# A change to a kernel

A Trainium2 kernel in raw Bass. Each change is traced through the code before it is run; then its result is given, and at the end why.

## The inputs

From the reference program:

~~~python
kernel_name = 'mk_vit_tower_cls_d1_tok_img512_r4_7e84dc'
~~~

The reference program's inputs, by name, type and shape:

~~~text
x: float32 [16, 96, 96, 3]
cls_tok: float32 [1, 1, 128]
L0_tok_conv_w: float32 [16, 16, 15, 128]
L0_tok_conv_b: float32 [128]
L0_tok_gamma: float32 [128]
L0_tok_beta: float32 [128]
L0_tok_dense_w: float32 [128, 128]
L0_tok_dense_b: float32 [128]
L0_attn_Wqkv: float32 [384, 128]
L0_attn_gamma: float32 [384]
L0_attn_beta: float32 [384]
L0_attn_Wproj: float32 [128, 128]
L0_attn_bproj: float32 [128]
L0_ffn_router_w: float32 [128, 8]
L0_ffn_w1: float32 [8, 128, 512]
L0_ffn_b1: float32 [8, 512]
L0_ffn_w2: float32 [8, 512, 128]
L0_ffn_b2: float32 [8, 128]
L0_ffn_gamma: float32 [8, 128]
L0_ffn_beta: float32 [8, 128]
~~~

## The kernel

This version passes the check below. Parts that the changes do not touch are left out, as marked.

~~~python
from contextlib import ExitStack
import numpy as np
import concourse.bass as bass
# ... lines 4 to 9 stand in the diff
B, IMG, CH, PATCH, D = 16, 96, 3, 16, 128
SIDE = IMG // PATCH
NP = SIDE * SIDE
NT = NP + 1
TOK = B * NT
PTOK = B * NP
TILES = -(-TOK // 128)
PAD = TILES * 128
HEADS, HD = 8, 16
E, F = 8, 512
FT = F // 128
BANK = 512
CUTS = ((0, BANK), (BANK, TOK))
PCUTS = ((0, BANK), (BANK, PTOK))
XROW = (IMG + 2) * CH
# ... lines 25 to 27 left out
V_B1, V_B2, V_CONVB, V_TG, V_TB, V_DENSEB, V_AG, V_AB, V_BPROJ, V_CLS, NV = 0, 32, 40, 41, 42, 43, 44, 47, 50, 51, 52
C_ID, C_CENTRE, C_NOT_LAST, C_NOT_FIRST, C_EVEN, C_ODD, C_RANK, C_TOP, C_BOTTOM, C_EPS, C_KEEP, CN = \
# ... lines 30 to 49 left out
        self.eng, self.sem, self.n = eng, sem, 0
# ... lines 51 to 55 left out
    def then(self, ins):
        self.mark(ins)
        self.wait()
def vit_layer(nc, consts, x, cls_tok, conv_w, conv_b, tok_g, tok_b, dense_w, dense_b, wqkv, attn_g, attn_b,
              wproj, bproj, router_w, w1, b1, w2, b2, ffn_g, ffn_b, out):
    with ExitStack() as ctx:
        def sb(name, shape, dt=F32):
            return ctx.enter_context(nc.sbuf_tensor(name, shape, dt))
        def sem(name):
            return ctx.enter_context(nc.semaphore(name))
        cst = sb("cst", [128, CN])
        ident = cst[:, C_ID:C_ID + 128]
# ... lines 68 to 70 left out
        ones = sb("ones", [128, 1])
        twos = sb("twos", [128, 128])
# ... lines 73 to 87 stand in the diff
        ysb = sb("ysb", [128, PTOK])
        sq = sb("sq", [128, PAD])
# ... lines 90 to 94 left out
        r_h = sb("r_h", [128, TILES])
        diag = sb("diag", [128, TILES, 128])
        h0 = sb("h0", [128, 2, PTOK])
        h1 = sb("h1", [128, PTOK])
        H = sb("H", [128, B, NT])
        Hc = sb("Hc", [128, B, NT])
        wt = sb("wt", [128, 4, D])
# ... lines 102 to 125 stand in the diff
        rw = sb("rw", [128, E])
        L = sb("L", [128, TILES, E])
        g = [sb(f"g{i}", [128, TILES, E]) for i in range(7)]
        gs = sb("gs", [128, 6, TILES])
        W8 = sb("W8", [128, TILES, E])
# ... lines 131 to 142 stand in the diff
        ssq = sb("ssq", [128, TILES])
# ... lines 144 to 153 stand in the diff
        s_halo_rows = sem("s_halo_rows")
        s_w = [sem(f"s_shift{i}") for i in range(5)]
        s_whalo, s_wt, s_dw, s_rw, s_w1, s_w2, s_gb = (sem(n) for n in
                                                      ("s_whalo", "s_wt", "s_dw", "s_rw", "s_w1", "s_w2", "s_gb"))
        pads = sem("pads")
        wpads = sem("wpads")
# ... lines 160 to 162 left out
        xt_ps, xt_act, xt_dve = sem("xt_ps"), sem("xt_act"), sem("xt_dve")
        small_ps, small_sb = sem("small_ps"), sem("small_sb")
        wk_ok, conv_ps, y_ok, sq_ok = sem("wk_ok"), sem("conv_ps"), sem("y_ok"), sem("sq_ok")
        dense_ok = sem("dense_ok")
# ... lines 167 to 173 stand in the diff
                                                    ("vt_ps", "vt_sb", "sc_ps", "sc_sb", "av_ps", "os_ok"))
        proj_ps, h2_ok, x3_ok = sem("proj_ps"), sem("h2_ok"), sem("x3_ok")
        h2t_ps, lg_ps, lg_sb, gap, gexp, gate_ok, wT_ps, wT_sb = (sem(n) for n in (
            "h2t_ps", "lg_ps", "lg_sb", "gap", "gexp", "gate_ok", "wT_ps", "wT_sb"))
        w2m_ok, w1_slot, w2_slot, b1_slot, out_ok, z_last = sem("w2m_ok"), sem("b1_slot"), sem("z_last"), sem("w1_slot"), sem("w2_slot"), sem("out_ok")
        g_ps, relu_ok, mm2_done, ysum_ok, turn_ps, ssq_ok, froot, z_ok, acc_ok, fch, ffac = (sem(n) for n in (
            "g_ps", "relu_ok", "mm2_done", "ysum_ok", "turn_ps", "ssq_ok", "froot", "z_ok", "acc_ok", "fch", "ffac"))
        beta_ps, beta_sb, s_out = sem("beta_ps"), sem("beta_sb"), sem("s_out")
        dve_own, pool_own, act_own = sem("dve_own"), sem("pool_own"), sem("act_own")
        def gather(copy, k):
            m, c = k // 3, k % 3
            pix = xin[:, 1 + 8 * m:9 + 8 * m, CH:CH + IMG * CH].rearrange("p r (j w c) -> p j r w c", w=PATCH, c=CH)
            return copy(own_px[:, k, :, :].rearrange("p j (r w) -> p j r w", w=PATCH), pix[:, :, :, :, c])
# ... lines 187 to 198 stand in the diff
            sp.wait_ge(wpads, 4)
            for s, step in ((0, 0), (1, 1), (2, -1), (3, PATCH), (4, -PATCH)):
# ... lines 201 to 207 left out
                                      wq[lo:hi, cols]).then_inc(s_w[s], 16)
            nc.sync.dma_start(wt[:, 0:3, :], wqkv.rearrange("(k p) c -> p k c", p=128)).then_inc(s_wt, 16)
# ... lines 210 to 220 stand in the diff
                n = min(128, TOK - 128 * t)
                nc.sync.dma_start(rows[128 * t:128 * t + n, :], acc[0:n, t, :]).then_inc(s_out, 16)
# ... lines 223 to 240 stand in the diff
                           (V_AG, attn_g.rearrange("(k d) -> k d", d=D)), (V_AB, attn_b.rearrange("(k d) -> k d", d=D)),
# ... lines 242 to 248 stand in the diff
            for side, col in ((0, 0), (1, PATCH + 1)):
                for c in range(CH):
# ... lines 251 to 255 left out
            for side, row, mask in ((2, 0, C_TOP), (3, PATCH + 1, C_BOTTOM)):
                for c in range(CH):
                    nc.gpsimd.tensor_scalar(
                        halo[:, :, c, side, :],
                        xw[:, row, 1:IMG + 1, c].rearrange("p (j w) -> p j w", w=PATCH),
                        cst[0:96, mask:mask + 1], None, ALU.mult).then_inc(halo_ok, 1)
            pool.wait_ge(small_sb, 2)
# ... lines 263 to 290 stand in the diff
            pe.wait_ge(s_vec, 160)
            nc.tensor.transpose(PS[:, 4, 0:NV], vec[0:NV, :], ident[0:NV, 0:NV]).then_inc(small_ps, 1)
            def turn(k, half):
# ... lines 294 to 296 left out
                for j in range(3):
                    pj = 3 * half + j
                    if k < 6:
                        pix, rows = own_px[:, k, pj, :], 128
# ... lines 301 to 316 left out
            for k in range(8):
# ... lines 318 to 330 left out
                rows = 128 if k < 7 else 64
                for n, (a, b) in enumerate(PCUTS):
                    mm = nc.tensor.matmul(PS[:, 6 + n, 0:b - a], wkc[0:rows, k, :], XT[0:rows, k, a:b],
                                          start=(k == 0), stop=(k == 7))
            mm.then_inc(conv_ps, 1)
            def squares(n, bank):
                pe.wait_ge(sq_ok, n)
                for t in range(TILES):
# ... lines 339 to 346 stand in the diff
            pe.wait_ge(dense_ok, 2)
            for v in range(2):
                for n, (a, b) in enumerate(PCUTS):
                    mm = nc.tensor.matmul(PS[:, 2 * v + n, 0:b - a], dwg[:, v, :], ysb[:, a:b], start=True, stop=True)
                mm.then_inc(t_ps, 1)
            squares(1, 6)
            pe.wait_ge(small_sb, 5)
# ... lines 354 to 360 stand in the diff
                    for part in range(3):
                        mm = nc.tensor.matmul(PS[:, bank + n, 0:b - a], wpart[:, part, which, :], xs[:, a:b],
                                              start=(part == 0), stop=(part == 2))
                mm.then_inc(qkv_ps, 1)
            def scores(rnd, banks):
                for p in range(4):
                    pr = 4 * rnd + p
                    for half in range(2):
                        col = NT * (2 * pr + half)
                        for hp in range(4):
                            mm = nc.tensor.matmul(
# ... lines 372 to 409 left out
            for t in range(TILES):
                n = min(128, TOK - 128 * t)
                mm = nc.tensor.transpose(tile5(6, t, n), H[:, :, :].rearrange("p b n -> p (b n)")[:, 128 * t:128 * t + n], ident)
            mm.then_inc(h2t_ps, 1)
            pe.wait_ge(x3_ok, 1)
            pe.wait_ge(s_rw, 16)
            for t in range(TILES):
                mm = nc.tensor.matmul(PS[:, 0, 16 + E * t:16 + E * t + E], X3[:, 128 * t:128 * t + 128], rw[:, :], start=True, stop=True)
# ... lines 418 to 433 stand in the diff
                mm.then_inc(turn_ps, 1)
            def window(e, slot, begin=False, end=False):
                for f in range(FT):
                    pe.wait_ge(relu_ok, e * FT + (f + 1))
                    if f < 2:
# ... lines 439 to 455 stand in the diff
            with pe.Fori(0, E // 2 - 1) as i:
                window(i * 2 + 1, 1)
                window(i * 2 + 2, 0)
            window(E - 1, 1, end=True)
            pe.wait_ge(gate_ok, 1)
            for t in range(TILES):
                mm = nc.tensor.transpose(tile5(0, t, E), W8[:, t, :], ident)
            mm.then_inc(wT_ps, 1)
            pe.wait_ge(ysum_ok, E)
            pe.wait_ge(z_ok, E)
# ... lines 466 to 468 left out
            for t in range(TILES):
                mm = nc.tensor.matmul(tile5(2, t), wT[:, 128 * t:128 * t + 128], fb[:, :], start=True, stop=True)
            mm.then_inc(beta_ps, 1)
        @block.scalar
        def _(act):
# ... lines 474 to 491 left out
            nc.scalar.copy(wtT[:, 0:4, :], PS[:, 5, :].rearrange("p (k c) -> p k c", k=4)).then_inc(small_sb, 1)
            act.wait_ge(small_ps, 4)
            nc.scalar.activation(c0[:, 0:1], PS[:, 4, 200:201], ACT.Identity,
# ... lines 495 to 500 stand in the diff
            act.wait_ge(h_ok, 2)
            nc.scalar.activation(sq[:, 0:PTOK], wide(6, PTOK), ACT.Square, bias=vecC[:, V_CONVB:V_CONVB + 1]).then_inc(sq_ok, 1)
# ... lines 503 to 511 left out
            nc.scalar.activation(Hc[:, :, 1:NT], h1[:, :].rearrange("p (b n) -> p b n", b=B), ACT.Identity,
                                 bias=c0[:, 1:2]).then_inc(h_ok, 1)
            act.wait_ge(h_ok, 3)
            nc.scalar.activation(sq[:, 0:TOK], Hc[:, :, :].rearrange("p b n -> p (b n)"), ACT.Square).then_inc(sq_ok, 1)
            root(2)
# ... lines 517 to 547 stand in the diff
                    nc.scalar.activation(junk[:, t, :], tile5(6, t), ACT.Square,
                                         accum_out=ssq[:, t:t + 1]).then_inc(ssq_ok, 1)
# ... lines 550 to 566 stand in the diff
            window(E - 1, 1, end=True)
            act.wait_ge(wT_ps, 1)
            nc.scalar.copy(wT[:, :], wide(0, PAD)[0:E, :]).then_inc(wT_sb, 1)
            statistics(E - 1)
# ... lines 571 to 576 stand in the diff
            dve.wait_ge(s_cst, 16)
            nc.vector.tensor_copy(identb[:, :], ident).then_inc(tails, 1)
# ... lines 579 to 582 left out
            def evacuate(k):
                rows = 128 if k < 7 else 64
# ... lines 585 to 619 left out
            own.then(nc.vector.tensor_scalar(nmean8[:, 0:1], mean8[:, 0:1], 1.0 / D, None, ALU.mult))
            nc.vector.tensor_scalar(dwg[:, 1, :], dwg[:, 0, :], nmean8[:, 0:1], None, ALU.subtract).then_inc(dense_ok, 2)
# ... lines 622 to 638 stand in the diff
                dve.wait_ge(root_ok, n)
                own.then(nc.vector.reciprocal(r_a[:, :], r_s[:, :]))
# ... lines 641 to 648 stand in the diff
            nc.vector.tensor_tensor(h1[:, :], wide(4, PTOK), h0[:, 1, :], ALU.mult).then_inc(h0_ok, 1)
            nc.vector.tensor_tensor(ysb[:, :], wide(4, PTOK), h0[:, 0, :], ALU.mult).then_inc(h0_ok, 1)
# ... lines 651 to 677 left out
            for n, which in enumerate((1, 0, 2)):
# ... lines 679 to 684 left out
                else:
                    nc.vector.tensor_scalar(kvs[:, which // 2, 0:TOK], pre2[:, which, :], RNE, None,
                                            ALU.subtract).then_inc(spike_ok, 1)
            for rnd in range(2):
# ... lines 689 to 694 stand in the diff
                for half in range(2):
                    own.mark(nc.vector.tensor_scalar(av0[:, 2 * rnd + half, :, :], o[half][:, :, 0, :],
# ... lines 697 to 705 left out
            nc.vector.scalar_tensor_tensor(flat_c, wide(6, TOK), vecC[:, V_BPROJ:V_BPROJ + 1], flat_c, ALU.add,
                                           ALU.add).then_inc(h2_ok, 1)
            dve.wait_ge(proj_ps, 2)
            nc.vector.scalar_tensor_tensor(flat_h, wide(4, TOK), vecT[:, V_BPROJ:V_BPROJ + 1], flat_h, ALU.add,
                                           ALU.add).then_inc(h2_ok, 1)
# ... lines 711 to 716 stand in the diff
            nc.vector.tensor_copy(L[:, :, :], PS[:, 0, 16:16 + TILES * E].rearrange("p (t e) -> p t e", e=E)).then_inc(lg_sb, 1)
            dve.wait_ge(lg_sb, 1)
            rank = cst[:, C_RANK:C_RANK + E].unsqueeze(1).to_broadcast([128, TILES, E])
            def best(level, values, top, pick):
# ... lines 721 to 724 left out
                own.then(nc.vector.tensor_tensor(pick, g[1][:, :, :], bc(gs[:, 5, :]), ALU.is_equal))
            best(0, L[:, :, :], gs[:, 0, :], g[2][:, :, :])
# ... lines 727 to 748 stand in the diff
                nc.vector.reciprocal(f_s[:, 2, :], f_s[:, 0, :]).then_inc(fch, 1)
                dve.wait_ge(fch, e * 5 + 2)
                nc.vector.tensor_tensor(f_s[:, 3, :], f_s[:, 1, :], f_s[:, 2, :], ALU.mult).then_inc(fch, 1)
                dve.wait_ge(fch, e * 5 + 3)
                nc.vector.tensor_tensor(f_s[:, 4, :], f_s[:, 3, :], f_s[:, 0, :], ALU.add).then_inc(fch, 1)
# ... lines 754 to 790 stand in the diff
def kernel(**inputs):
# ... lines 792 to 802 left out
~~~

## The check

Each version is built for the chip and then run in the instruction-level simulator with its race detector on. The run must end, and the outputs must be finite and agree with the reference within bounds. A version can fail by a data race, a semaphore race, a deadlock, NaN or inf, wrong values, a read of memory that it has not written, or a refusal by the build. The simulator fills memory that was never written with NaN and refuses most reads of bytes that still belong to an earlier tile.

## Change 1, to the kernel above

~~~diff
--- before.py
+++ after.py
@@ -4,6 +4,7 @@
 from concourse import mybir
 F32 = mybir.dt.float32
 BF16 = mybir.dt.bfloat16
+F32R = mybir.dt.float32r
 ALU = mybir.AluOpType
 ACT = mybir.ActivationFunctionType
 AX = mybir.AxisListType
@@ -73,15 +74,6 @@
         vec = sb("vec", [64, 128])
         vecT = sb("vecT", [128, NV])
         vecC = sb("vecC", [128, NV])
-        xin = sb("xin", [96, PATCH + 2, XROW])
-        halo = sb("halo", [96, SIDE, CH, 4, PATCH])
-        own_px = sb("own_px", [96, 6, SIDE, 128])
-        XT = sb("XT", [128, 8, PTOK])
-        wsh = sb("wsh", [128, 5, 2, CH * D])
-        wk = sb("wk", [128, 8, D])
-        wkc = sb("wkc", [128, 8, D])
-        mean8 = sb("mean8", [128, 8])
-        nmean8 = sb("nmean8", [128, 8])
         dw = sb("dw", [128, D])
         dwg = sb("dwg", [128, 2, D])
         c0 = sb("c0", [128, 2])
@@ -102,24 +94,16 @@
         wtT = sb("wtT", [128, 5, D])
         wrem = sb("wrem", [128, 2, 5, D])
         wpart = sb("wpart", [128, 3, 5, D], BF16)
-        spk = sb("spk", [128, TOK])
-        spk2 = sb("spk2", [128, TOK])
         xs = sb("xs", [128, TOK], BF16)
         bnst = sb("bnst", [128, 3, 2, 6])
         bnmv = sb("bnmv", [128, 3, 2])
         bn_s = sb("bn_s", [128, 8, 3])
         bn_scale = sb("bn_scale", [128, 3])
         bn_shift = sb("bn_shift", [128, 3])
-        xt_room = XT[:, :, :].rearrange("p k n -> p (k n)")
-        wsh_room = wsh[:, :, :, :].rearrange("p s m n -> p (s m n)")
-        pre = xt_room[:, 0:3 * TOK].rearrange("p (k n) -> p k n", k=3)
-        pre2 = wsh_room[:, 0:3 * TOK].rearrange("p (k n) -> p k n", k=3)
         qe = sb("qe", [128, 2, TOK], BF16)
         kvs = sb("kvs", [128, 2, PAD], BF16)
         vtok = sb("vtok", [128, B // 2, D], BF16)
         A = sb("A", [128, 4, B // 2, 2 * NT], BF16)
-        av0 = sb("av0", [128, 4, 4, NT])
-        av = sb("av", [128, B, NT])
         av2 = sb("av2", [128, TOK])
         os_ = sb("os", [128, TOK], BF16)
         X3 = sb("X3", [128, PAD])
@@ -131,12 +115,6 @@
         wT = sb("wT", [E, PAD])
         fb = sb("fb", [E, D])
         gbc = sb("gbc", [128, E, D])
-        w1r = sb("w1r", [128, E, F])
-        w2r = sb("w2r", [128, E, FT, D])
-        w2m = sb("w2m", [128, E, FT])
-        w1s = sb("w1s", [128, 2, F])
-        w2s = sb("w2s", [128, 2, FT, D])
-        hs = xt_room[:, 3 * TOK:3 * TOK + FT * TOK].rearrange("p (f n) -> p f n", f=FT)
         ysum = sb("ysum", [128, PAD])
         junk = sb("junk", [128, TILES, 128], BF16)
         b1s = sb("b1s", [128, 2, FT])
@@ -144,10 +122,43 @@
         f_s = sb("f_s", [128, 6, TILES])
         frw = sb("frw", [128, TILES])
         z = sb("z", [128, TILES, D])
+        zg = sb("zg", [128, TILES, D])
         acc = sb("acc", [128, TILES, D])
+        with ExitStack() as scope:
+            def room(name, shape, dt=F32):
+                return scope.enter_context(nc.sbuf_tensor(name, shape, dt))
+            xin = room("xin", [96, PATCH + 2, XROW])
+            halo = room("halo", [96, SIDE, CH, 4, PATCH])
+            own_px = room("own_px", [96, 6, SIDE, 128])
+            XT = room("XT", [128, 8, PTOK])
+            wsh = room("wsh", [128, 5, 2, CH * D])
+            wk = room("wk", [128, 8, D])
+            wkc = room("wkc", [128, 8, D])
+            mean8 = room("mean8", [128, 8])
+            nmean8 = room("nmean8", [128, 8])
+        raw = sb("raw", [128, 2, E // 2, F])
+        parts = sb("parts", [128, E, 4, F], F32R)
+        slot_w = sb("slot_w", [128, 2, 4, F], F32R)
+        cen = sb("cen", [128, 2, F])
+        w2m = sb("w2m", [128, E, FT])
+        w2s = sb("w2s", [128, E, FT])
+        rel = sb("rel", [128, 2, TOK])
+        with ExitStack() as scope:
+            pre = scope.enter_context(nc.sbuf_tensor("pre", [128, 3, TOK], F32))
+            pre2 = scope.enter_context(nc.sbuf_tensor("pre2", [128, 3, TOK], F32))
+            spk = scope.enter_context(nc.sbuf_tensor("spk", [128, TOK], F32))
+            spk2 = scope.enter_context(nc.sbuf_tensor("spk2", [128, TOK], F32))
+            av0 = scope.enter_context(nc.sbuf_tensor("av0", [128, 4, 4, NT], F32))
+            av = scope.enter_context(nc.sbuf_tensor("av", [128, B, NT], F32))
+        hs = sb("hs", [128, 2, FT, TOK], F32R)
+        X3p = sb("X3p", [128, 2, TOK], F32R)
         PS = ctx.enter_context(nc.psum_tensor("PS", [128, 8, BANK], F32))
         def wide(bank, cols):
             return PS[:, bank:bank + 2, :].rearrange("p b n -> p (b n)")[:, 0:cols]
+        def halves(bank):
+            return PS[:, bank:bank + 2, 0:TOK // 2]
+        def in_halves(row):
+            return row.rearrange("p (h n) -> p h n", h=2)
         def tile5(bank, t, rows=128):
             return PS[0:rows, bank + t // 4, (t % 4) * 128:(t % 4) * 128 + 128]
         s_cst, s_x, s_vec = sem("s_cst"), [sem("s_x0"), sem("s_x1")], sem("s_vec")
@@ -167,7 +178,9 @@
         var_ps, v_ok, root_ok, diag_ok, bc_ps = sem("var_ps"), sem("v_ok"), sem("root_ok"), sem("diag_ok"), sem("bc_ps")
         t_ps, t_sb = sem("t_ps"), sem("t_sb")
         h0_ok, h_ok = sem("h0_ok"), sem("h_ok")
-        wparts_ok, xs_ok = sem("wparts_ok"), sem("xs_ok")
+        wcen_ok, wpart_ok, wrem_ok, xs_ok = sem("wcen_ok"), sem("wpart_ok"), sem("wrem_ok"), sem("xs_ok")
+        w1_high, w1_low, w2_cen, w2_high, w2_low = (sem(n) for n in ("w1_high", "w1_low", "w2_cen", "w2_high", "w2_low"))
+        x3p_ok, hi_ok, lo_dve, lo_pool, zg_ok = (sem(n) for n in ("x3p_ok", "hi_ok", "lo_dve", "lo_pool", "zg_ok"))
         qkv_ps, bn_var, bn_root, bn_ok, pre_ok, spike_ok = (sem(n) for n in
                                                             ("qkv_ps", "bn_var", "bn_root", "bn_ok", "pre_ok", "spike_ok"))
         vt_ps, vt_sb, sc_ps, sc_sb, av_ps, os_ok = (sem(n) for n in
@@ -187,12 +200,12 @@
         block = ctx.enter_context(nc.Block())
         @block.sync
         def _(sp):
-            nc.sync.dma_start(cst[:, :], consts).then_inc(s_cst, 16)
             bands = x.rearrange("b (i r) w c -> (b i) r (w c)", r=PATCH)
-            sp.wait_ge(pads, 3)
             for m in range(2):
                 nc.sync.dma_start(xin[:, 1 + 8 * m:9 + 8 * m, CH:CH + IMG * CH],
                                   bands[:, 8 * m:8 * m + 8, :]).then_inc(s_x[m], 16)
+            nc.sync.dma_start(cst[:, :], consts).then_inc(s_cst, 16)
+            sp.wait_ge(pads, 2)
             nc.sync.dma_start(xin[1:96, 0, CH:CH + IMG * CH], bands[0:95, PATCH - 1, :]).then_inc(s_halo_rows, 16)
             nc.sync.dma_start(xin[0:95, PATCH + 1, CH:CH + IMG * CH], bands[1:96, 0, :]).then_inc(s_halo_rows, 16)
             wq = conv_w.rearrange("i j c d -> (i j) (c d)")
@@ -210,11 +223,43 @@
             nc.sync.dma_start(wt[:, 3, :], wproj).then_inc(s_wt, 16)
             nc.sync.dma_start(dw[:, :], dense_w).then_inc(s_dw, 16)
             nc.sync.dma_start(rw[:, :], router_w).then_inc(s_rw, 16)
-            nc.sync.dma_start(w2r[:, :, :, :], w2.rearrange("e (f p) d -> p e f d", p=128)).then_inc(s_w2, 16)
-            nc.sync.dma_start(w1r[:, :, :], w1.rearrange("e p f -> p e f")).then_inc(s_w1, 16)
+            sides = (conv_w[:, 0, 3:6, :], conv_w[:, PATCH - 1, 6:9, :], conv_w[0, :, 9:12, :], conv_w[PATCH - 1, :, 12:15, :])
+            for s, w in enumerate(sides):
+                nc.sync.dma_start(wk[16 * s:16 * s + 16, 6:8, :], w[:, 0:3:2, :]).then_inc(s_whalo, 16)
+                nc.sync.dma_start(wk[64 + 16 * s:80 + 16 * s, 6, :], w[:, 1, :]).then_inc(s_whalo, 16)
             nc.sync.dma_start(gbc[:, :, :].rearrange("p e d -> p (e d)"),
                               ffn_g.rearrange("e d -> (e d)").partition_broadcast(128)).then_inc(s_gb, 16)
             nc.sync.dma_start(fb[:, :], ffn_b).then_inc(s_gb, 16)
+            for half in range(2):
+                if half:
+                    sp.wait_ge(w1_low, E // 2)
+                    sp.wait_ge(w2_cen, E // 2)
+                else:
+                    sp.wait_ge(xt_ps, 16)
+                four = slice(half * E // 2, (half + 1) * E // 2)
+                nc.sync.dma_start(raw[:, 1, :, :].rearrange("p e (f d) -> p e f d", d=D),
+                                  w2[four].rearrange("e (f p) d -> p e f d", p=128)).then_inc(s_w2, 16)
+                nc.sync.dma_start(raw[:, 0, :, :], w1[four].rearrange("e p f -> p e f")).then_inc(s_w1, 16)
+            def fill(e, slot):
+                one = e if isinstance(e, int) else bass.ds(e, 1)
+                src = parts[:, e, :, :] if isinstance(e, int) else parts[:, bass.ds(e, 1), :, :].rearrange("p o k f -> p (o k) f")
+                nc.sync.dma_start(slot_w[:, slot, 0:2, :].bitcast(F32), src[:, 0:2, :].bitcast(F32)).then_inc(w1_slot, 16)
+                nc.sync.dma_start(slot_w[:, slot, 2:4, :].bitcast(F32), src[:, 2:4, :].bitcast(F32)).then_inc(w2_slot, 16)
+                nc.sync.dma_start(b1s[:, slot, :], vecT[:, bass.ds(e * FT + V_B1, FT)]).then_inc(b1_slot, 16)
+            for e in range(2):
+                sp.wait_ge(w1_low, e + 1)
+                sp.wait_ge(w1_high, e + 1)
+                sp.wait_ge(w2_low, e + 1)
+                sp.wait_ge(w2_high, e + 1)
+                fill(e, e)
+            sp.wait_ge(w1_low, E)
+            sp.wait_ge(w1_high, E)
+            sp.wait_ge(w2_low, E)
+            sp.wait_ge(w2_high, E)
+            with sp.Fori(0, E // 2 - 1) as i:
+                for slot in range(2):
+                    sp.wait_ge(mm2_done, i * (2 * FT) + (slot + 1) * FT)
+                    fill(i * 2 + (slot + 2), slot)
             rows = out.rearrange("b n d -> (b n) d")
             for t in range(TILES):
                 sp.wait_ge(out_ok, t + 1)
@@ -223,18 +268,6 @@
             sp.wait_ge(s_out, 16 * TILES)
         @block.gpsimd
         def _(pool):
-            nc.gpsimd.memset(xin[:, 0, :], 0.0).then_inc(pads, 1)
-            nc.gpsimd.memset(xin[:, PATCH + 1, :], 0.0).then_inc(pads, 1)
-            nc.gpsimd.memset(xin[:, 1:PATCH + 1, :].rearrange("p r (w c) -> p r w c", c=CH)[:, :, 0:IMG + 2:IMG + 1, :],
-                             0.0).then_inc(pads, 1)
-            nc.gpsimd.memset(wsh[96:128, 1, 1, :], 0.0).then_inc(wpads, 1)
-            nc.gpsimd.memset(wsh[0:32, 2, 0, :], 0.0).then_inc(wpads, 1)
-            nc.gpsimd.memset(wsh[96:128, 3, 1, :], 0.0).then_inc(wpads, 1)
-            nc.gpsimd.memset(wsh[0:32, 4, 0, :], 0.0).then_inc(wpads, 1)
-            sides = (conv_w[:, 0, 3:6, :], conv_w[:, PATCH - 1, 6:9, :], conv_w[0, :, 9:12, :], conv_w[PATCH - 1, :, 12:15, :])
-            for s, w in enumerate(sides):
-                nc.gpsimd.dma_start(wk[16 * s:16 * s + 16, 6:8, :], w[:, 0:3:2, :]).then_inc(s_whalo, 16)
-                nc.gpsimd.dma_start(wk[64 + 16 * s:80 + 16 * s, 6, :], w[:, 1, :]).then_inc(s_whalo, 16)
             for row, v in ((V_B1, b1.rearrange("e (f p) -> (e f) p", p=128)), (V_B2, b2),
                            (V_CONVB, conv_b.rearrange("(a d) -> a d", a=1)), (V_TG, tok_g.rearrange("(a d) -> a d", a=1)),
                            (V_TB, tok_b.rearrange("(a d) -> a d", a=1)), (V_DENSEB, dense_b.rearrange("(a d) -> a d", a=1)),
@@ -242,7 +275,7 @@
                            (V_BPROJ, bproj.rearrange("(a d) -> a d", a=1)), (V_CLS, cls_tok.rearrange("a b d -> (a b) d"))):
                 nc.gpsimd.dma_start(vec[row:row + v.shape[0], :], v).then_inc(s_vec, 16)
             xw = xin[:, :, :].rearrange("p r (w c) -> p r w c", c=CH)
-            pool.wait_ge(wpads, 4)
+            pool.wait_ge(pads, 3)
             pool.wait_ge(s_cst, 16)
             pool.wait_ge(s_x[0], 16)
             pool.wait_ge(s_x[1], 16)
@@ -263,28 +296,54 @@
             pool.wait_ge(tails, 8)
             nc.gpsimd.tensor_scalar(H[:, :, 0], sq[:, 0:B], 0.0, vecT[:, V_CLS:V_CLS + 1], ALU.mult, ALU.add).then_inc(h_ok, 1)
             nc.gpsimd.tensor_scalar(Hc[:, :, 0], sq[:, 0:B], 0.0, vecC[:, V_CLS:V_CLS + 1], ALU.mult, ALU.add).then_inc(h_ok, 1)
-            def prepare(e, slot):
-                nc.gpsimd.tensor_copy(w1s[:, slot, :], w1r[:, bass.ds(e, 1), :].rearrange("p o f -> p (o f)")).then_inc(w1_slot, 1)
-                nc.gpsimd.tensor_tensor(w2s[:, slot, :, :], w2r[:, bass.ds(e, 1), :, :].rearrange("p o f d -> p (o f) d"),
-                                        w2m[:, bass.ds(e, 1), :].rearrange("p o f -> p (o f)").unsqueeze(2).to_broadcast([128, FT, D]),
-                                        ALU.subtract).then_inc(w2_slot, 1)
-                nc.gpsimd.tensor_copy(b1s[:, slot, :], vecT[:, bass.ds(e * FT + V_B1, FT)]).then_inc(b1_slot, 1)
+            left = wtT[:, :, :]
+            for part in range(2):
+                pool.wait_ge(wpart_ok, part + 1)
+                nc.gpsimd.tensor_tensor(wrem[:, part, :, :], left, wpart[:, part, :, :], ALU.subtract).then_inc(wrem_ok, 1)
+                left = wrem[:, part, :, :]
+            for e in range(E):
+                at = e % (E // 2)
+                if at == 0:
+                    pool.wait_ge(s_w2, 16 * (e // 4 + 1))
+                    pool.wait_ge(s_w1, 16 * (e // 4 + 1))
+                pool.wait_ge(w2m_ok, e + 1)
+                if e >= 2:
+                    pool.wait_ge(w2_high, e - 1)
+                nc.gpsimd.tensor_tensor(cen[:, e % 2, :].rearrange("p (f d) -> p f d", d=D),
+                                        raw[:, 1, at, :].rearrange("p (f d) -> p f d", d=D),
+                                        w2m[:, e, :].unsqueeze(2).to_broadcast([128, FT, D]), ALU.subtract).then_inc(w2_cen, 1)
+                pool.wait_ge(w1_high, e + 1)
+                nc.gpsimd.tensor_tensor(parts[:, e, 1, :], raw[:, 0, at, :], parts[:, e, 0, :].bitcast(F32),
+                                        ALU.subtract).then_inc(w1_low, 1)
+                pool.wait_ge(w2_high, e + 1)
+                nc.gpsimd.tensor_tensor(parts[:, e, 3, :], cen[:, e % 2, :], parts[:, e, 2, :].bitcast(F32),
+                                        ALU.subtract).then_inc(w2_low, 1)
+            def low(e, f, begin=False):
+                pool.wait_ge(hi_ok, e * FT + (f + 1))
+                if not begin:
+                    pool.wait_ge(mm2_done, e * FT + (f + 1 - FT))
+                nc.gpsimd.tensor_tensor(hs[:, 1, f, :], rel[:, f % 2, :], hs[:, 0, f, :].bitcast(F32),
+                                        ALU.subtract).then_inc(lo_pool, 1)
             def add(e):
                 pool.wait_ge(z_ok, e + 2)
-                nc.gpsimd.tensor_tensor(acc[:, :, :], acc[:, :, :], z[:, :, :], ALU.add).then_inc(acc_ok, 1)
-            pool.wait_ge(s_w1, 16)
-            pool.wait_ge(w2m_ok, 1)
-            prepare(0, 0)
-            prepare(1, 1)
-            pool.wait_ge(z_ok, 1)
+                gamma = gbc[:, e:e + 1, :] if isinstance(e, int) else gbc[:, bass.ds(e, 1), :]
+                nc.gpsimd.tensor_tensor(zg[:, :, :], z[:, :, :], gamma.to_broadcast([128, TILES, D]), ALU.mult).then_inc(zg_ok, 1)
+                pool.wait_ge(zg_ok, e + 1)
+                pool.wait_ge(acc_ok, e + 1)
+                nc.gpsimd.tensor_tensor(acc[:, :, :], acc[:, :, :], zg[:, :, :], ALU.add).then_inc(acc_ok, 1)
+            def window(e, begin=False, end=False):
+                low(e, 3, begin)
+                if not begin:
+                    add(e - 1)
+                if not end:
+                    low(e + 1, 1)
+            low(0, 1, begin=True)
+            pool.wait_ge(s_gb, 32)
+            window(0, begin=True)
             with pool.Fori(0, E // 2 - 1) as i:
-                for slot in range(2):
-                    pool.wait_ge(mm2_done, i * (2 * FT) + (slot + 1) * FT)
-                    prepare(i * 2 + (slot + 2), slot)
-                    pool.wait_ge(acc_ok, i * 2 + (slot + 1))
-                    add(i * 2 + slot)
-            pool.wait_ge(acc_ok, E - 1)
-            add(E - 2)
+                window(i * 2 + 1)
+                window(i * 2 + 2)
+            window(E - 1, end=True)
         @block.tensor
         def _(pe):
             pe.wait_ge(s_cst, 16)
@@ -339,8 +398,8 @@
                     mm = nc.tensor.matmul(PS[:, bank, t:t + 1], sq[:, 128 * t:128 * t + 128], ones[:, :], start=True, stop=True)
                 mm.then_inc(var_ps, 1)
             def spread(n, bank):
-                pe.wait_ge(diag_ok, n)
                 for t in range(TILES):
+                    pe.wait_ge(diag_ok, TILES * (n - 1) + t + 1)
                     mm = nc.tensor.matmul(tile5(bank, t), twos[:, :], diag[:, t, :], start=True, stop=True)
                 mm.then_inc(bc_ps, 1)
             pe.wait_ge(y_ok, 1)
@@ -354,7 +413,7 @@
             spread(1, 4)
             squares(2, 6)
             spread(2, 4)
-            pe.wait_ge(wparts_ok, 1)
+            pe.wait_ge(wpart_ok, 3)
             pe.wait_ge(xs_ok, 1)
             for which, bank in ((1, 0), (0, 2), (2, 6)):
                 for n, (a, b) in enumerate(CUTS):
@@ -418,16 +477,18 @@
             mm.then_inc(lg_ps, 1)
             pe.wait_ge(lg_sb, 1)
             pe.wait_ge(bc_ps, 3)
+            def exact(bank, w, x, start, stop):
+                for k, (i, j) in enumerate(((0, 0), (0, 1), (1, 0))):
+                    for n in range(2):
+                        mm = nc.tensor.matmul(PS[:, bank + n, 0:TOK // 2], w[i], x[j][:, n * TOK // 2:(n + 1) * TOK // 2],
+                                              start=start and k == 0, stop=stop and k == 2)
+                return mm
             def first(slot, f):
-                for n, (a, b) in enumerate(CUTS):
-                    mm = nc.tensor.matmul(PS[:, 2 * (f % 2) + n, 0:b - a], w1s[:, slot, 128 * f:128 * f + 128], X3[:, a:b],
-                                          start=True, stop=True)
-                mm.then_inc(g_ps, 1)
+                exact(2 * (f % 2), [slot_w[:, slot, k, 128 * f:128 * f + 128] for k in (0, 1)],
+                      [X3p[:, k, :] for k in (0, 1)], True, True).then_inc(g_ps, 1)
             def second(slot, f):
-                for n, (a, b) in enumerate(CUTS):
-                    mm = nc.tensor.matmul(PS[:, 4 + n, 0:b - a], w2s[:, slot, f, :], hs[:, f, a:b],
-                                          start=(f == 0), stop=(f == FT - 1))
-                mm.then_inc(mm2_done, 1)
+                exact(4, [slot_w[:, slot, k, 128 * f:128 * f + 128] for k in (2, 3)],
+                      [hs[:, k, f, :] for k in (0, 1)], f == 0, f == FT - 1).then_inc(mm2_done, 1)
             def turn_back():
                 for t in range(TILES):
                     mm = nc.tensor.transpose(tile5(6, t), ysum[:, 128 * t:128 * t + 128], ident)
@@ -439,17 +500,24 @@
                         first(slot, f + 2)
                     elif not end:
                         if f == 2:
-                            pe.wait_ge(w1_slot, e + 2)
+                            pe.wait_ge(w1_slot, e * 16 + 32)
                         first(1 - slot, f - 2)
                     if f == 0:
-                        pe.wait_ge(w2_slot, e + 1)
+                        pe.wait_ge(w2_slot, e * 16 + 16)
                         if not begin:
                             pe.wait_ge(ysum_ok, e)
+                    pe.wait_ge(hi_ok, e * FT + (f + 1))
+                    if f % 2:
+                        pe.wait_ge(lo_pool, e * 2 + (f // 2 + 1))
+                    else:
+                        pe.wait_ge(lo_dve, e * 2 + (f // 2 + 1))
                     second(slot, f)
-                    if f == 1 and not begin:
+                    if f == 0 and not begin:
+                        pe.wait_ge(ysum_ok, e)
                         pe.wait_ge(z_ok, e)
                         turn_back()
-            pe.wait_ge(w1_slot, 1)
+            pe.wait_ge(w1_slot, 16)
+            pe.wait_ge(x3p_ok, 2)
             first(0, 0)
             first(0, 1)
             window(0, 0, begin=True)
@@ -495,6 +563,18 @@
                                  bias=vecT[:, V_DENSEB:V_DENSEB + 1]).then_inc(small_sb, 1)
             act.wait_ge(small_ps, 5)
             nc.scalar.copy(c0[:, 1:2], PS[:, 4, 202:203]).then_inc(small_sb, 1)
+            act.wait_ge(wcen_ok, 1)
+            nc.scalar.copy(wpart[:, 0, :, :], wtT[:, :, :]).then_inc(wpart_ok, 1)
+            for part in (1, 2):
+                act.wait_ge(wrem_ok, part)
+                nc.scalar.copy(wpart[:, part, :, :], wrem[:, part - 1, :, :]).then_inc(wpart_ok, 1)
+            def high(e):
+                at = e % (E // 2)
+                act.wait_ge(s_w1, 16 * (e // 4 + 1))
+                act.wait_ge(conv_ps, 1)
+                nc.scalar.copy(parts[:, e, 0, :], raw[:, 0, at, :]).then_inc(w1_high, 1)
+                act.wait_ge(w2_cen, e + 1)
+                nc.scalar.copy(parts[:, e, 2, :], cen[:, e % 2, :]).then_inc(w2_high, 1)
             act.wait_ge(conv_ps, 1)
             nc.scalar.activation(ysb[:, :], wide(6, PTOK), ACT.Identity, bias=vecC[:, V_CONVB:V_CONVB + 1]).then_inc(y_ok, 1)
             act.wait_ge(tails, 8)
@@ -517,31 +597,35 @@
             act.wait_ge(h0_ok, 2)
             nc.scalar.activation(H[:, :, 1:NT], ysb[:, :].rearrange("p (b n) -> p b n", b=B), ACT.Identity,
                                  bias=c0[:, 0:1]).then_inc(h_ok, 1)
+            for e in range(3):
+                high(e)
             act.wait_ge(bn_var, 1)
             nc.scalar.activation(bn_s[:, 0, :], bnmv[:, :, 1], ACT.Sqrt, bias=cst[:, C_EPS + 1:C_EPS + 2]).then_inc(bn_root, 1)
             act.wait_ge(bn_ok, 1)
             for which, bank in ((1, 0), (0, 2), (2, 6)):
                 nc.scalar.activation(pre[:, which, :], wide(bank, TOK), ACT.Relu, scale=bn_scale[:, which:which + 1],
                                      bias=bn_shift[:, which:which + 1]).then_inc(pre_ok, 1)
+            high(3)
             act.wait_ge(vt_ps, 1)
             nc.scalar.copy(vtok[:, :, :].rearrange("p r d -> p (r d)"), PS[:, 5, :].bitcast(BF16)).then_inc(vt_sb, 1)
+            for e in (4, 5):
+                high(e)
             act.wait_ge(h2_ok, 1)
             nc.scalar.activation(sq[:, 0:TOK], Hc[:, :, :].rearrange("p b n -> p (b n)"), ACT.Square).then_inc(sq_ok, 1)
             root(3)
+            for e in (6, 7):
+                high(e)
             act.wait_ge(h2t_ps, 1)
             nc.scalar.copy(acc[:, 0:4, :], PS[:, 6, :].rearrange("p (t d) -> p t d", d=D)).then_inc(acc_ok, 1)
             nc.scalar.copy(acc[0:TOK - 512, 4, :], PS[0:TOK - 512, 7, 0:D]).then_inc(z_ok, 1)
-            act.wait_ge(gap, 1)
-            nc.scalar.activation(gs[:, 3, :], gs[:, 2, :], ACT.Exp).then_inc(gexp, 1)
-            act.wait_ge(gexp, 1)
-            nc.scalar.activation(junk[:, 0, 0:1], cst[:, C_EPS:C_EPS + 1], ACT.Sqrt).then_inc(act_own, 1)
             def relu(e, slot, f, begin=False):
                 act.wait_ge(g_ps, e * FT + (f + 1))
+                if f == 0:
+                    act.wait_ge(b1_slot, e * 16 + 16)
                 if not begin:
-                    act.wait_ge(mm2_done, e * FT + (f + 1 - FT))
-                if f == 0:
-                    act.wait_ge(b1_slot, e + 1)
-                nc.scalar.activation(hs[:, f, :], wide(2 * (f % 2), TOK), ACT.Relu, bias=b1s[:, slot, f:f + 1]).then_inc(relu_ok, 1)
+                    act.wait_ge(hi_ok, e * FT + (f - 1))
+                    act.wait_ge(lo_pool if f % 2 else lo_dve, e * 2 + f // 2)
+                nc.scalar.activation(in_halves(rel[:, f % 2, :]), halves(2 * (f % 2)), ACT.Relu, bias=b1s[:, slot, f:f + 1]).then_inc(relu_ok, 1)
             def statistics(e):
                 act.wait_ge(turn_ps, e + 1)
                 for t in range(TILES):
@@ -550,17 +634,31 @@
                 act.wait_ge(ssq_ok, e * TILES + TILES)
                 nc.scalar.activation(f_s[:, 0, :], ssq[:, :], ACT.Sqrt, scale=1.0 / D,
                                      bias=cst[:, C_EPS + 2:C_EPS + 3]).then_inc(froot, 1)
+            def scale(e):
+                act.wait_ge(ffac, e + 1)
+                act.wait_ge(acc_ok, e + 1)
+                for t in range(TILES):
+                    zt = nc.scalar.activation(z[:, t, :], tile5(6, t), ACT.Copy, scale=frw[:, t:t + 1])
+                zt.then_inc(z_ok, 1)
             def window(e, slot, begin=False, end=False):
-                relu(e, slot, 2, begin)
-                relu(e, slot, 3, begin)
+                relu(e, slot, 2)
                 if not begin:
                     statistics(e - 1)
+                relu(e, slot, 3)
                 if not end:
                     relu(e + 1, 1 - slot, 0)
+                if not begin:
+                    scale(e - 1)
+                if not end:
                     relu(e + 1, 1 - slot, 1)
             relu(0, 0, 0, begin=True)
             relu(0, 0, 1, begin=True)
             window(0, 0, begin=True)
+            act.wait_ge(gap, 1)
+            nc.scalar.activation(gs[:, 3, :], gs[:, 2, :], ACT.Exp).then_inc(gexp, 1)
+            act.wait_ge(gexp, 1)
+            nc.scalar.activation(junk[:, 0, 0:1], cst[:, C_EPS:C_EPS + 1], ACT.Sqrt).then_inc(act_own, 1)
+            act.wait_ge(act_own, 1)
             with act.Fori(0, E // 2 - 1) as i:
                 window(i * 2 + 1, 1)
                 window(i * 2 + 2, 0)
@@ -571,6 +669,12 @@
         @block.vector
         def _(dve):
             own = Steps(dve, dve_own)
+            for row in (0, PATCH + 1):
+                nc.vector.memset(xin[:, row, :], 0.0).then_inc(pads, 1)
+            nc.vector.memset(xin[:, 1:PATCH + 1, :].rearrange("p r (w c) -> p r w c", c=CH)[:, :, 0:IMG + 2:IMG + 1, :],
+                             0.0).then_inc(pads, 1)
+            for s, rows, m in ((1, slice(96, 128), 1), (2, slice(0, 32), 0), (3, slice(96, 128), 1), (4, slice(0, 32), 0)):
+                nc.vector.memset(wsh[rows, s, m, :], 0.0).then_inc(wpads, 1)
             for tile_, val in ((ones[:, :], 1.0), (twos[:, :], 2.0), (sq[:, :], 1.0), (kvs[:, :, TOK:PAD], 0.0),
                                (X3[:, TOK:PAD], 0.0), (ysum[:, TOK:PAD], 0.0), (acc[:, TILES - 1, :], 0.0)):
                 nc.vector.memset(tile_, val).then_inc(tails, 1)
@@ -622,17 +726,14 @@
             dve.wait_ge(small_sb, 3)
             own.then(nc.vector.tensor_reduce(mean8[:, 1:2], wtT[:, 3, :], AX.X, ALU.add))
             own.then(nc.vector.tensor_scalar(nmean8[:, 1:2], mean8[:, 1:2], 1.0 / D, None, ALU.mult))
-            own.then(nc.vector.tensor_scalar(wtT[:, 4, :], wtT[:, 3, :], nmean8[:, 1:2], None, ALU.subtract))
-            left = wtT[:, :, :]
-            for part in range(3):
-                own.then(nc.vector.tensor_copy(wpart[:, part, :, :], left))
-                if part < 2:
-                    own.then(nc.vector.tensor_tensor(wrem[:, part, :, :], left, wpart[:, part, :, :], ALU.subtract))
-                    left = wrem[:, part, :, :]
-            dve.sem_inc(wparts_ok, 1)
-            dve.wait_ge(s_w2, 16)
-            own.then(nc.vector.tensor_reduce(w2m[:, :, :], w2r[:, :, :, :], AX.X, ALU.add))
-            nc.vector.tensor_scalar(w2m[:, :, :], w2m[:, :, :], 1.0 / D, None, ALU.mult).then_inc(w2m_ok, 1)
+            nc.vector.tensor_scalar(wtT[:, 4, :], wtT[:, 3, :], nmean8[:, 1:2], None, ALU.subtract).then_inc(wcen_ok, 1)
+            def row_means(e):
+                dve.wait_ge(s_w2, 16 * (e // 4 + 1))
+                own.then(nc.vector.tensor_reduce(w2s[:, e, :], raw[:, 1, e % (E // 2), :].rearrange("p (f d) -> p f d", d=D),
+                                                 AX.X, ALU.add))
+                nc.vector.tensor_scalar(w2m[:, e, :], w2s[:, e, :], 1.0 / D, None, ALU.mult).then_inc(w2m_ok, 1)
+            for e in range(E // 2):
+                row_means(e)
             def factor(n, bank):
                 dve.wait_ge(var_ps, n)
                 nc.vector.tensor_scalar(r_v[:, :], PS[:, bank, 0:TILES], 1.0 / D, EPS[n - 1], ALU.mult, ALU.add).then_inc(v_ok, 1)
@@ -641,8 +742,8 @@
                 own.then(nc.vector.tensor_tensor(r_b[:, :], r_v[:, :], r_a[:, :], ALU.mult))
                 own.then(nc.vector.tensor_tensor(r_c[:, :], r_b[:, :], r_s[:, :], ALU.add))
                 own.then(nc.vector.reciprocal(r_h[:, :], r_c[:, :]))
-                nc.vector.tensor_tensor(diag[:, :, :], ident.unsqueeze(1).to_broadcast([128, TILES, 128]),
-                                        r_h[:, :].unsqueeze(2).to_broadcast([128, TILES, 128]), ALU.mult).then_inc(diag_ok, 1)
+                for t in range(TILES):
+                    nc.vector.tensor_scalar(diag[:, t, :], ident, r_h[:, t:t + 1], None, ALU.mult).then_inc(diag_ok, 1)
             factor(1, 6)
             dve.wait_ge(bc_ps, 1)
             dve.wait_ge(t_sb, 2)
@@ -689,6 +790,8 @@
                 dve.wait_ge(sc_ps, rnd + 1)
                 nc.vector.tensor_scalar(A[:, :, 4 * rnd:4 * rnd + 4, :].rearrange("p g r n -> p g (r n)"),
                                         PS[:, 4 * rnd:4 * rnd + 4, 0:8 * NT], CAP, None, ALU.min).then_inc(sc_sb, 1)
+            for e in range(E // 2, E):
+                row_means(e)
             for rnd in range(2):
                 dve.wait_ge(av_ps, rnd + 1)
                 o = [PS[:, 2 * rnd + half, 0:8 * NT].rearrange("p (r e n) -> p r e n", e=2, n=NT) for half in range(2)]
@@ -711,6 +814,10 @@
             factor(3, 0)
             dve.wait_ge(bc_ps, 3)
             nc.vector.tensor_tensor(X3[:, 0:TOK], wide(2, TOK), flat_c, ALU.mult).then_inc(x3_ok, 1)
+            dve.wait_ge(x3_ok, 1)
+            nc.vector.tensor_copy(X3p[:, 0, :], X3[:, 0:TOK]).then_inc(x3p_ok, 1)
+            dve.wait_ge(x3p_ok, 1)
+            nc.vector.tensor_tensor(X3p[:, 1, :], X3[:, 0:TOK], X3p[:, 0, :].bitcast(F32), ALU.subtract).then_inc(x3p_ok, 1)
             def bc(col):
                 return col.unsqueeze(2).to_broadcast([128, TILES, E])
             dve.wait_ge(lg_ps, 1)
@@ -727,22 +834,23 @@
             own.then(nc.vector.scalar_tensor_tensor(g[3][:, :, :], g[2][:, :, :], -3.0e38, L[:, :, :], ALU.mult, ALU.add))
             best(1, g[3][:, :, :], gs[:, 1, :], g[4][:, :, :])
             nc.vector.tensor_tensor(gs[:, 2, :], gs[:, 1, :], gs[:, 0, :], ALU.subtract).then_inc(gap, 1)
-            dve.wait_ge(gexp, 1)
-            own.then(nc.vector.tensor_scalar(gs[:, 4, :], gs[:, 3, :], 1.0, None, ALU.add))
-            own.then(nc.vector.reciprocal(gs[:, 5, :], gs[:, 4, :]))
-            own.then(nc.vector.tensor_tensor(gs[:, 4, :], gs[:, 3, :], gs[:, 5, :], ALU.mult))
-            own.then(nc.vector.tensor_tensor(g[5][:, :, :], g[2][:, :, :], bc(gs[:, 5, :]), ALU.mult))
-            own.then(nc.vector.tensor_tensor(g[6][:, :, :], g[4][:, :, :], bc(gs[:, 4, :]), ALU.mult))
-            nc.vector.tensor_tensor(W8[:, :, :], g[5][:, :, :], g[6][:, :, :], ALU.add).then_inc(gate_ok, 1)
-            dve.wait_ge(gate_ok, 1)
-            def close_sum(e, slot, begin=False):
+            def close_sum(e):
                 dve.wait_ge(mm2_done, e * FT + FT)
-                if not begin:
+                if not (isinstance(e, int) and e == 0):
                     dve.wait_ge(turn_ps, e)
                 bias = vecC[:, V_B2 + e:V_B2 + e + 1] if isinstance(e, int) else vecC[:, bass.ds(e + V_B2, 1)]
-                nc.vector.scalar_tensor_tensor(ysum[:, 0:TOK], wide(4, TOK), bias, X3[:, 0:TOK], ALU.add,
+                nc.vector.scalar_tensor_tensor(in_halves(ysum[:, 0:TOK]), halves(4), bias, in_halves(X3[:, 0:TOK]), ALU.add,
                                                ALU.add).then_inc(ysum_ok, 1)
-            def finish(e, last=False):
+            def split(e, f, begin=False):
+                dve.wait_ge(relu_ok, e * FT + (f + 1))
+                if not begin:
+                    dve.wait_ge(mm2_done, e * FT + (f + 1 - FT))
+                nc.vector.tensor_copy(hs[:, 0, f, :], rel[:, f % 2, :]).then_inc(hi_ok, 1)
+                if f % 2 == 0:
+                    dve.wait_ge(hi_ok, e * FT + (f + 1))
+                    nc.vector.tensor_tensor(hs[:, 1, f, :], rel[:, f % 2, :], hs[:, 0, f, :].bitcast(F32),
+                                            ALU.subtract).then_inc(lo_dve, 1)
+            def finish(e):
                 dve.wait_ge(ssq_ok, e * TILES + TILES)
                 nc.vector.tensor_scalar(f_s[:, 1, :], ssq[:, :], 1.0 / D, EPS[2], ALU.mult, ALU.add).then_inc(fch, 1)
                 dve.wait_ge(froot, e + 1)
@@ -754,37 +862,50 @@
                 dve.wait_ge(fch, e * 5 + 4)
                 nc.vector.reciprocal(f_s[:, 5, :], f_s[:, 4, :]).then_inc(fch, 1)
                 dve.wait_ge(fch, e * 5 + 5)
+                dve.wait_ge(z_ok, e + 1)
                 gate = W8[:, :, e:e + 1] if isinstance(e, int) else W8[:, :, bass.ds(e, 1)]
                 nc.vector.scalar_tensor_tensor(frw[:, :], f_s[:, 5, :], 2.0, gate.rearrange("p t o -> p (t o)"), ALU.mult,
                                                ALU.mult).then_inc(ffac, 1)
-                dve.wait_ge(ffac, e + 1)
-                dve.wait_ge(acc_ok, e + 1)
-                gamma = gbc[:, e, :] if isinstance(e, int) else gbc[:, bass.ds(e, 1), :].rearrange("p o d -> p (o d)")
-                for t in range(TILES):
-                    zt = nc.vector.scalar_tensor_tensor(z[:, t, :], tile5(6, t), frw[:, t:t + 1], gamma, ALU.mult, ALU.mult)
-                    if last:
-                        zt.then_inc(z_last, 1)
-                if not last:
-                    zt.then_inc(z_ok, 1)
-            def window(e, slot, begin=False):
-                if not begin:
-                    finish(e - 1)
-                close_sum(e, slot, begin)
-            dve.wait_ge(s_gb, 32)
-            window(0, 0, begin=True)
+            def window(e, end=False):
+                close_sum(e - 1)
+                split(e, 2)
+                split(e, 3)
+                finish(e - 1)
+                if not end:
+                    split(e + 1, 0)
+                    split(e + 1, 1)
+            split(0, 0, begin=True)
+            split(0, 1, begin=True)
+            split(0, 2, begin=True)
+            split(0, 3, begin=True)
+            split(1, 0)
+            split(1, 1)
+            dve.wait_ge(gexp, 1)
+            own.then(nc.vector.tensor_scalar(gs[:, 4, :], gs[:, 3, :], 1.0, None, ALU.add))
+            own.then(nc.vector.reciprocal(gs[:, 5, :], gs[:, 4, :]))
+            own.then(nc.vector.tensor_tensor(gs[:, 4, :], gs[:, 3, :], gs[:, 5, :], ALU.mult))
+            own.then(nc.vector.tensor_tensor(g[5][:, :, :], g[2][:, :, :], bc(gs[:, 5, :]), ALU.mult))
+            own.then(nc.vector.tensor_tensor(g[6][:, :, :], g[4][:, :, :], bc(gs[:, 4, :]), ALU.mult))
+            nc.vector.tensor_tensor(W8[:, :, :], g[5][:, :, :], g[6][:, :, :], ALU.add).then_inc(gate_ok, 1)
+            dve.wait_ge(gate_ok, 1)
             with dve.Fori(0, E // 2 - 1) as i:
-                window(i * 2 + 1, 1)
-                window(i * 2 + 2, 0)
-            window(E - 1, 1)
+                window(i * 2 + 1)
+                window(i * 2 + 2)
+            window(E - 1, end=True)
+            close_sum(E - 1)
             dve.wait_ge(beta_ps, 1)
             dve.wait_ge(acc_ok, E)
             nc.vector.tensor_tensor(acc[:, :, :].rearrange("p t d -> p (t d)"), wide(2, PAD),
                                     acc[:, :, :].rearrange("p t d -> p (t d)"), ALU.add).then_inc(beta_sb, 1)
-            finish(E - 1, last=True)
+            finish(E - 1)
+            dve.wait_ge(ffac, E)
+            for t in range(TILES):
+                nc.vector.scalar_tensor_tensor(zg[:, t, :], tile5(6, t), frw[:, t:t + 1], gbc[:, E - 1, :], ALU.mult,
+                                               ALU.mult).then_inc(z_last, 1)
             dve.wait_ge(beta_sb, 1)
             for t in range(TILES):
                 dve.wait_ge(z_last, t + 1)
-                nc.vector.tensor_tensor(acc[:, t, :], acc[:, t, :], z[:, t, :], ALU.add).then_inc(out_ok, 1)
+                nc.vector.tensor_tensor(acc[:, t, :], acc[:, t, :], zg[:, t, :], ALU.add).then_inc(out_ok, 1)
 _INS = ['x', 'cls_tok', 'L0_tok_conv_w', 'L0_tok_conv_b', 'L0_tok_gamma', 'L0_tok_beta', 'L0_tok_dense_w',
         'L0_tok_dense_b', 'L0_attn_Wqkv', 'L0_attn_gamma', 'L0_attn_beta', 'L0_attn_Wproj', 'L0_attn_bproj',
         'L0_ffn_router_w', 'L0_ffn_w1', 'L0_ffn_b1', 'L0_ffn_w2', 'L0_ffn_b2', 'L0_ffn_gamma', 'L0_ffn_beta']
~~~

### Trace

1. Hunks in order.
- F32R is named.
- Conv buffers move into a scope that closes. `raw`, `parts`, `slot_w`, `cen`, `w2m`, `w2s`, `rel` follow, then a second scope (`pre` to `av`), then `hs`, `X3p`. `zg` is new.
- `wparts_ok` is replaced by `wcen_ok`, `wpart_ok`, `wrem_ok`; there are new split semaphores.
- SP: band loads first, `wk` halo loads, `raw` in two halves, `fill` of `slot_w` and `b1s`.
- Pool: memsets leave; `wrem`, `cen`, low parts, `low`, `add` through `zg` arrive.
- PE: `exact` on banks 0-5, new waits, `turn_back` at f == 0.
- ACT: `wpart`, `high`, `rel`, `scale`. DVE: memsets, `row_means`, per-tile `diag`, `X3p`, `split`, `finish`.

2. Space. Removed: the room buffers (86256 bytes), spk/spk2/av0/av (9472), w1r/w2r (32768), old w2m (128), w1s/w2s (8192), in all 136816. Added: `zg` 2560, and a stack reaching 131072 (107392 through `rel`, plus 18944 for `hs`, 4736 for `X3p`). That is 133632, so the total shrinks.

3. Do the overlays meet live data? Relative to the scope's start, `raw` is 0-16384 on `xin`; SP waits `xt_ps` 16, which is two halves of eight transposes, after which `own_px` and `halo` have been consumed. `parts` covers 16384-81920, over `halo`, `own_px`, `XT`, `wsh` and `wk`; `high` waits `conv_ps` 1, and Pool's writes wait on `w1_high`. `slot_w` starts at 81920 over `wkc` and `mean8`; `fill` waits `w1_low`, and Pool had waited for `wpart_ok`, which follows `wcen_ok`. `X3p` lies on `av0` and `av`, written only after the projection results were used. These overlays close.

4. Could weight preparation deadlock? ACT stops on `wcen_ok` before `y_ok`; DVE gives it after `small_sb` 3, before `factor(1)`. `high(0)` wants `w2_cen` 1; Pool wants `w2m_ok` 1, placed before `factor(1)`. For half 1, SP wants `w1_low` 4, from `high(3)` after `pre`; `row_means(4)` sits after both `sc_sb` writes, and `vtok` follows `high(3)`, which asks only for `w2_cen` 4. No cycle shows. The `raw` halves share `s_w1` and `s_w2`, but half 1 is issued only after the consumers of half 0 had waited for 16, so those counts are unambiguous.

5. Are `rel` and `hs` safe? `relu(e,f)` waits `hi_ok` 4e+f-1, the split of (e,f-2). Its `lo_*` threshold is 2e+f//2: for (1,1) that is `lo_pool` 2, the low part of (0,3); for (0,2) it is `lo_dve` 1. `split` and `low` wait on `mm2_done` 4e+f-3, the preceding expert's use of that chunk. PE waits on both parts before `second`. Counts agree for e = 0, 4 and 7.

6. PSUM. `first(slot,f+2)` returns to the same bank pair after `relu_ok` for f. Banks 4 and 5 are restarted after `ysum_ok` e. Banks 6 and 7 are rewritten after `z_ok` e, which includes `scale(e-2)`. `exact` opens each bank at k = 0 and 296 columns fit. `start` for `second` is true only at f = 0, k = 0. Bank order holds.

7. The accumulator. `scale(e)` waits `acc_ok` e+1, so the preceding add has read `zg`, and its multiply has read `z`. `frw` is rewritten after `z_ok` e+1. `ssq` is rewritten after `ffac` through `scale`. This is ordered.

8. `slot_w` and its semaphores. Formerly Pool instructions incremented by 1 on one engine; now three DMAs per expert increment by 16 each. For e = 0 and e = 1, `fill(e, e)` issues in succession. SP waits only for `w1_low`, `w1_high`, `w2_low`, `w2_high` at e+1 between them. Does anything make `fill(1)` start after `fill(0)` has landed, or after `pe.wait_ge(w1_slot, 16)` has passed? None of the four mentioned semaphores depends on `w1_slot`; Pool and ACT prepare expert 1 independently.

9. So two DMAs, each adding 16 to `w1_slot`, may be in flight while PE waits for 16. The Trainium skill's DMA page states that each participating engine posts its own +1 and completion is not FIFO per issuing engine; with two in flight on one semaphore, a threshold for the first can be met partly by the second. `first(0, 0)` could then read `slot_w[:, 0, 0:2, :]` incompletely written. `act.wait_ge(b1_slot, e * 16 + 16)` and `pe.wait_ge(w2_slot, e * 16 + 16)` at e = 0 have the same defect.

10. Does the loop close it later? `fill(2)` follows `mm2_done` 4, `fill(3)` follows `mm2_done` 8. The wait `w1_slot` 48 is met in `window(1)` at f = 2, before `mm2_done` 8, so `w1_slot` is ordered there. The wait `w2_slot` 48 is in `window(2)`, after it, so fills 2 and 3 can overlap on `w2_slot`. `b1_slot` 48 is waited on in `relu(2,·,0)`, which `second(1,3)` does not require. The fault recurs there too.

11. Other operands. Pool touches only SBUF. DMA views bitcast both sides to F32, so no cast is asked. F32R tiles are written as F32R by copies and subtractions or through that DMA; whether the builder accepts DMA-written bytes as rounded, the Trainium skill does not say. `scale` uses a per-partition pointer scale, which ACT takes.

12. Weighing: arithmetic, overlays and ordinary engine counts hold. The shared DMA semaphore in step 8 is unordered by any printed line on every schedule, already at `w1_slot` 16, ahead of the loop cases. The code elsewhere waits for full totals (`s_vec` 160) or keeps separate semaphores (`s_x`, `s_w`). The forecast is a semaphore race, the remaining doubt being whether the detector orders DMAs of one queue.

Verdict before the run: it fails with a semaphore race (chance of passing: 20 in 100).

### Result

The version failed with a semaphore race.

~~~text
SemaphoreRace: PE (I-738) waits for semaphore $180 b1_slot >= 16, which can be met by SP (I-93) (incremented it to 16) and also by SP (I-100) (incremented it to 32): on hardware the wait may pass after either.
~~~

## Trying a fix

Steps 8 and 9 found it. Semaphore $180, named b1_slot, is the variable `w1_slot`, since the declaration swaps names; I-93 and I-100 are the fills of experts 0 and 1. All three slot semaphores, also step 10's loop cases, need one semaphore per slot.

~~~diff
--- before.py
+++ after.py
@@ -189,5 +189,8 @@
         h2t_ps, lg_ps, lg_sb, gap, gexp, gate_ok, wT_ps, wT_sb = (sem(n) for n in (
             "h2t_ps", "lg_ps", "lg_sb", "gap", "gexp", "gate_ok", "wT_ps", "wT_sb"))
-        w2m_ok, w1_slot, w2_slot, b1_slot, out_ok, z_last = sem("w2m_ok"), sem("b1_slot"), sem("z_last"), sem("w1_slot"), sem("w2_slot"), sem("out_ok")
+        w2m_ok, out_ok, z_last = sem("w2m_ok"), sem("out_ok"), sem("z_last")
+        w1_slot = [sem("w1_slot0"), sem("w1_slot1")]
+        w2_slot = [sem("w2_slot0"), sem("w2_slot1")]
+        b1_slot = [sem("b1_slot0"), sem("b1_slot1")]
         g_ps, relu_ok, mm2_done, ysum_ok, turn_ps, ssq_ok, froot, z_ok, acc_ok, fch, ffac = (sem(n) for n in (
             "g_ps", "relu_ok", "mm2_done", "ysum_ok", "turn_ps", "ssq_ok", "froot", "z_ok", "acc_ok", "fch", "ffac"))
@@ -244,7 +247,7 @@
                 one = e if isinstance(e, int) else bass.ds(e, 1)
                 src = parts[:, e, :, :] if isinstance(e, int) else parts[:, bass.ds(e, 1), :, :].rearrange("p o k f -> p (o k) f")
-                nc.sync.dma_start(slot_w[:, slot, 0:2, :].bitcast(F32), src[:, 0:2, :].bitcast(F32)).then_inc(w1_slot, 16)
-                nc.sync.dma_start(slot_w[:, slot, 2:4, :].bitcast(F32), src[:, 2:4, :].bitcast(F32)).then_inc(w2_slot, 16)
-                nc.sync.dma_start(b1s[:, slot, :], vecT[:, bass.ds(e * FT + V_B1, FT)]).then_inc(b1_slot, 16)
+                nc.sync.dma_start(slot_w[:, slot, 0:2, :].bitcast(F32), src[:, 0:2, :].bitcast(F32)).then_inc(w1_slot[slot], 16)
+                nc.sync.dma_start(slot_w[:, slot, 2:4, :].bitcast(F32), src[:, 2:4, :].bitcast(F32)).then_inc(w2_slot[slot], 16)
+                nc.sync.dma_start(b1s[:, slot, :], vecT[:, bass.ds(e * FT + V_B1, FT)]).then_inc(b1_slot[slot], 16)
             for e in range(2):
                 sp.wait_ge(w1_low, e + 1)
@@ -501,8 +504,8 @@
                     elif not end:
                         if f == 2:
-                            pe.wait_ge(w1_slot, e * 16 + 32)
+                            pe.wait_ge(w1_slot[1 - slot], e * 8 + (16 + 8 * slot))
                         first(1 - slot, f - 2)
                     if f == 0:
-                        pe.wait_ge(w2_slot, e * 16 + 16)
+                        pe.wait_ge(w2_slot[slot], e * 8 + (16 - 8 * slot))
                         if not begin:
                             pe.wait_ge(ysum_ok, e)
@@ -517,5 +520,5 @@
                         pe.wait_ge(z_ok, e)
                         turn_back()
-            pe.wait_ge(w1_slot, 16)
+            pe.wait_ge(w1_slot[0], 16)
             pe.wait_ge(x3p_ok, 2)
             first(0, 0)
@@ -622,5 +625,5 @@
                 act.wait_ge(g_ps, e * FT + (f + 1))
                 if f == 0:
-                    act.wait_ge(b1_slot, e * 16 + 16)
+                    act.wait_ge(b1_slot[slot], e * 8 + (16 - 8 * slot))
                 if not begin:
                     act.wait_ge(hi_ok, e * FT + (f - 1))
~~~

Each semaphore now counts one slot: 16, 32, 48, 64. The next fill of a slot follows the `mm2_done` total of its previous expert, and that total follows every PE and ACT wait on the slot. The formulas give 16 for experts 0 and 1 and 32 for 2 and 3. Three more semaphores are allocated, which should fit. The main risk is a second fault, such as an overlay race or a rounding refusal, that the first one hid. Chance of passing: 72 in 100.

The patched version passed the check.

The run confirms that the patched version passes; it was not run on a chip. The patch cures the fault: each wait counts the DMAs of one slot, with no wait added and no overlap given up. No run tested the hunks for `w2_slot` and `b1_slot` alone, so those rest on the code. The three added semaphores fitted, and no second fault showed. `s_w1` and `s_w2` need no mending.

## Why change 1 failed

The Trainium skill's DMA page gives the rule: a DMA's increment arrives in parts from several engines, so two DMAs in flight on one semaphore can fill an early threshold together. Before the change, the Pool engine prepared both slots with compute instructions in queue order, each adding 1.

A chip could be harmed: by that page PE may read weights not yet landed in `slot_w`. Whether timing would bring it about is not run.

The trace in hindsight. Steps 8 and 9 decided it, and step 12 put `w1_slot` 16 first, the wait in the message; the trace did not mention that this variable carries the label `b1_slot`.

Step 4 is false in "asks only for `w2_cen` 4": `high(3)` also waits for `s_w1` 16 and `conv_ps` 1, both already passed in `high(0)`, so its finding stands.

Step 3's "two halves of eight transposes" rests on left-out increments.

Step 12 is too broad in "waits for full totals (`s_vec` 160) or keeps separate semaphores": `s_w1` and `s_w2` each count two DMAs and are waited on at 16 first. They are safe for the reason in step 4, that half 1 is issued only after those waits have passed, so the forecast stands.

The result settles step 12's doubt: the detector does not order the two DMAs. The passing run shows that the build accepts the F32R slots of step 11. Step 10's recurrences on `w2_slot` and `b1_slot` are absent from the patched version, where fills 2 and 3 count on different semaphores. Step 10 left out the waits at 32 on `w2_slot` and `b1_slot`: `fill(2)` follows `mm2_done` 4 and the waits for `w1_low`, `w1_high`, `w2_low` and `w2_high` at `E`, which require neither wait nor the landing of those two copies of `fill(1)`. The patch separates these two fills as well.

To carry over. When copies into two slots move from one compute engine to DMAs, check for each wait that the next DMA on that semaphore is ordered after the wait, or after the increments that the wait counts; it races if it is ordered after neither. Match a reported semaphore label to its variable at the declaration.
